# A change to a kernel

A Trainium2 kernel in Tile. Each change is traced through the code before it is run; then its result is given, and at the end why.

## The inputs

From the reference program:

~~~python
kernel_name = 'mk_perceiver_d1_seqx_r4_5a2f39'
~~~

The reference program's inputs, by name, type and shape:

~~~text
x: float32 [2, 256, 512]
ctx_2048: float32 [2, 4096, 512]
itok_BxS_0_1023: int32 [2, 256]
L0_xattn_W_kvc: float32 [512, 128]
L0_xattn_W_dq: float32 [512, 192]
L0_xattn_W_uq: float32 [192, 2048]
L0_xattn_W_qr: float32 [192, 1024]
L0_xattn_W_uk: float32 [128, 2048]
L0_xattn_W_kr: float32 [128, 64]
L0_xattn_W_uv: float32 [128, 2048]
L0_xattn_W_o: float32 [2048, 512]
L0_attn_Wq: float32 [512, 1024]
L0_attn_Wk: float32 [512, 512]
L0_attn_Wv: float32 [512, 512]
L0_attn_Wo: float32 [1024, 512]
L0_ffn_w_gate: float32 [1408, 512]
L0_ffn_w_up: float32 [1408, 512]
L0_ffn_w_down: float32 [512, 1408]
L0_ffn_up_reorder_index: int32 [512]
L0_ffn_down_reorder_index: int32 [1408]
~~~

## The kernel

This version passes the check below. Parts that the changes do not touch are left out, as marked.

~~~python
from contextlib import ExitStack
import numpy as np
import concourse.bass as bass
import concourse.tile as tile
from concourse import bass_utils, mybir
from concourse._compat import with_exitstack
F32 = mybir.dt.float32
F16 = mybir.dt.float16
BF = mybir.dt.bfloat16
I32 = mybir.dt.int32
AF = mybir.ActivationFunctionType
ALU = mybir.AluOpType
AX = mybir.AxisListType
PSUM = bass.MemoryType.PSUM
DRAM = bass.MemoryType.DRAM
B, S, D = 2, 256, 512
LK = 4096
H1, HD1, KVC, QC, RD = 16, 128, 128, 192, 64
HD = 64
FI = 1408
NW = 9
NT = B * S // 128
NM = FI // 128
WS = 64.0
IWS = 1.0 / 64.0
NEG = -1e30
SC1 = float(1.0 / np.sqrt(np.float32(HD1 + RD)))
NBUF = dict(L=2, Q=1, QA=1, M=4, R=4, OC=2, NA=2, G=3, ST=4, V=5, FA=2, FB=4, U=4)
PBUF = dict(acc=2, sc=2, tr=2, mm=2)
@with_exitstack
def tile_perceiver_block(
    ctx: ExitStack,
    tc: tile.TileContext,
    x: bass.AP,
    ctxT: bass.AP,
    ipk: bass.AP,
    seg8_in: bass.AP,
    segr_in: bass.AP,
    wdq: bass.AP,
    wuqT: bass.AP,
    wukT: bass.AP,
    wuvT: bass.AP,
    wo1: bass.AP,
    wqr: bass.AP,
    wkvp: bass.AP,
    wqkv: bass.AP,
    wo2: bass.AP,
    wgu: bass.AP,
    wd: bass.AP,
    cs_k: bass.AP,
    cpk: bass.AP,
    out: bass.AP,
):
    nc = tc.nc
    act, dve, pool, pe, sp = nc.scalar, nc.vector, nc.gpsimd, nc.tensor, nc.sync
    cst = ctx.enter_context(tc.tile_pool(name="cst", bufs=1))
    wk = ctx.enter_context(tc.tile_pool(name="wk", bufs=1))
    sm = ctx.enter_context(tc.tile_pool(name="sm", bufs=3))
    dr = ctx.enter_context(tc.tile_pool(name="dr", bufs=1, space=DRAM))
    ps = ctx.enter_context(tc.tile_pool(name="ps", bufs=2, space=PSUM))
    tab = dr.tile([B * LK, 224], F32, name="tab")
    tabs = dr.tile([B * 256, 224], F32, name="tabs")
    gd = dr.tile([NT * 128, NW, 224], F32, name="gd")
    def T(cls, shape, dt, name):
        return wk.tile(shape, dt, name=name, tag=cls, bufs=NBUF[cls])
    def P(cls, shape, dt, name):
        return ps.tile(shape, dt, name=name, tag=cls, bufs=PBUF[cls])
    def C(shape, dt, name):
        return cst.tile(shape, dt, name=name)
    def Z(shape, dt, name):
        return sm.tile(shape, dt, name=name)
    def split(hi, lo, src, scale=1.0):
        act.activation(hi, src, AF.Copy, scale=scale)
        if scale == 1.0:
            dve.tensor_sub(lo, src, hi)
        else:
            dve.scalar_tensor_tensor(lo, src, scale, hi, ALU.mult, ALU.subtract)
    def mm3(acc, ahi, alo, bhi, blo, first, last):
        pe.matmul(acc, ahi, bhi, start=first, stop=False)
        pe.matmul(acc, ahi, blo, start=False, stop=False)
        pe.matmul(acc, alo, bhi, start=False, stop=last)
    def merge(main, *fills):
        fills = [[f, n, 0.0] for f, n in fills]
        for _ in main:
            for f in fills:
                f[2] += f[1]
                while f[2] >= 1.0:
                    f[2] -= 1.0
                    next(f[0], None)
    def drain(*gens):
        for g in gens:
            for _ in g:
                pass
    seg8 = T("V", [128, 16], I32, "seg8")
    sp.dma_start(seg8, seg8_in)
    ipk_s = C([128, NT + 4 + NM], I32, "ipk_s")
    segr = T("V", [1, B * S], I32, "segr")
    sp.dma_start(segr, segr_in)
    sp.dma_start(ipk_s, ipk)
    wkvp_s = T("OC", [128, 1088], F32, "wkvp_s")
    sp.dma_start(wkvp_s, wkvp)
    cp = C([128, 840], F32, "cp")
    act.dma_start(cp, cpk)
    segq, ui, di = ipk_s[:, 0:NT], ipk_s[:, NT:NT + 4], ipk_s[:, NT + 4:NT + 4 + NM]
    ident, tri, iota = cp[:, 0:128], cp[:, 128:256], cp[:, 256:384]
    csq = cp[:, 384:640].rearrange("p (t s d) -> p t s d", t=2, s=2)
    hotf, offm = cp[:, 640:768], cp[:, 768:840]
    xs = [C([128, D], F32, f"xs{t}") for t in range(NT)]
    id16 = C([128, 128], F16, "id16")
    dve.tensor_copy(id16, ident)
    mhalf = C([128, 1], F32, "mhalf")
    pool.memset(mhalf, -0.5)
    hot = C([128, 128], BF, "hot")
    dve.tensor_copy(hot, hotf)
    segmx = C([1, 1], F32, "segmx")
    dve.tensor_reduce(segmx, segr, AX.X, ALU.max)
    nblk = C([1, 1], I32, "nblk")
    dve.tensor_scalar(nblk, segmx, 1.0 / 256.0, 0.5 + 1.0 / 512.0, ALU.mult, ALU.add)
    gi = C([128, NT], I32, "gi")
    dve.tensor_scalar(gi, segq, -8.0, 0.0, ALU.add, ALU.max)
    gis = C([128, NT], I32, "gis")
    dve.tensor_scalar(gis[:, 0:2], gi[:, 0:2], 247.0, None, ALU.min)
    dve.tensor_scalar(gis[:, 2:4], gi[:, 2:4], 247.0, 256.0, ALU.min, ALU.add)
    dve.tensor_scalar(gi[:, 2:4], gi[:, 2:4], float(LK), None, ALU.add)
    dl = T("U", [128, 16], F32, "dl")
    dve.tensor_scalar(dl, seg8, 8.0, None, ALU.min)
# ... lines 127 to 140 left out
    act.copy(wkv[:, :, 128:192], pw[:, 0:256].rearrange("p (k r) -> p k r", r=64))
    def rope(dst, src, tt, nh, a=None, b=None):
        s3 = src.rearrange("p (h d) -> p h d", d=64)
        if a is None:
# ... lines 145 to 147 left out
        b3 = b[:, 0:nh * 64].rearrange("p (h d) -> p h d", d=64)
        cos = tt[:, 0:1, :].broadcast_to([128, nh, 64])
        sin = tt[:, 1:2, :].broadcast_to([128, nh, 64])
        dve.tensor_mul(a3, s3, cos)
        dve.tensor_mul(b3[:, :, 0:32], s3[:, :, 32:64], sin[:, :, 0:32])
        dve.tensor_mul(b3[:, :, 32:64], s3[:, :, 0:32], sin[:, :, 32:64])
        pool.tensor_add(dst, a[:, 0:nh * 64], b[:, 0:nh * 64])
    def table_block(dst, b, cols, rows, room=None):
        if room is None:
            ct = T("M", [128, 4, 256], F32, "ct")
            cs = T("U", [128, 2, 2, RD], F32, "cs")
            tbs = [T("FA", [128, 224], F32, "tb") for _ in range(2)]
            ra, kf = T("V", [128, 2, 2, 64], F32, "ra"), T("FB", [128, 2, 64], F32, "kf")
        else:
            big = T(room, [128, 2112], F32, "tblk")
            ct = big[:, 0:1024].rearrange("p (k s) -> p k s", k=4)
            cs = big[:, 1024:1280].rearrange("p (a b d) -> p a b d", a=2, b=2)
            tbs = [big[:, 1280 + i * 224:1504 + i * 224] for i in range(2)]
            ra = big[:, 1728:1984].rearrange("p (a b d) -> p a b d", a=2, b=2)
            kf = big[:, 1984:2112].rearrange("p (a d) -> p a d", a=2)
        sp.dma_start(ct, ctxT[b].rearrange("(k p) s -> p k s", p=128)[:, :, cols])
        act.dma_start(cs, cs_k[cols, :, :].rearrange("(t p) s d -> p t s d", p=128))
        for kt in range(2):
            pt = P("mm", [128, 512], F32, "pt")
            for k in range(4):
                pe.matmul(pt[:, 0:192], ct[:, k, kt * 128:(kt + 1) * 128], wkv[:, k, :],
                          start=(k == 0), stop=(k == 3))
            tb = tbs[kt]
            act.copy(tb[:, 0:128], pt[:, 0:128])
            rope(kf[:, kt], pt[:, 128:192], cs[:, kt], 1, ra[:, kt, 0], ra[:, kt, 1])
            th = tb.bitcast(F16)
            dve.tensor_copy(th[:, 256:384].rearrange("p (a d) -> p a d", a=2), kf[:, kt, None, :].broadcast_to([128, 2, RD]))
            dve.tensor_sub(th[:, 384:448], kf[:, kt], th[:, 256:320])
            sp.dma_start(dst[rows(kt), :], tb)
    for b in range(B):
        table_block(tabs, b, slice(0, 256), lambda kt: slice(b * 256 + kt * 128, b * 256 + (kt + 1) * 128))
    for t in range(NT):
        sp.dma_start(xs[t], x[t * 128:(t + 1) * 128, :])
    def norm(src, dst):
        st = Z([128, 6], F32, "bn")
        dve.bn_stats(st, src)
        mv = Z([128, 2], F32, "mv")
        dve.bn_aggr(mv, st)
        ve = Z([128, 1], F32, "ve")
        dve.tensor_scalar(ve, mv[:, 1:2], 1e-5, None, ALU.add)
        rs = Z([128, 1], F32, "rs")
        pool.tensor_tensor(rs, ve, mhalf, ALU.pow)
        dve.tensor_scalar(dst, src, mv[:, 0:1], rs, ALU.subtract, ALU.mult)
    def transpose_split(src, hi, lo):
        pt = P("tr", [128, 512], F32, "ptr")
        for k in range(4):
            pe.transpose(pt[:, k * 128:(k + 1) * 128], src[:, k * 128:(k + 1) * 128], ident)
        split(hi, lo, pt.rearrange("p (k t) -> p k t", k=4))
    wql = T("Q", [128, 6, 1024], F16, "wql")
    wdqh, wdql, wqrh, wqrl = wql[:, 0], wql[:, 1], wql[:, 2:4], wql[:, 4:6]
    st = T("ST", [128, 1024], F32, "wst")
    sp.dma_start(st.rearrange("p (k c) -> p k c", k=4), wdq.rearrange("(k p) c -> p k c", p=128))
    split(wdqh, wdql, st, WS)
    qc = T("G", [128, 3, 512], F16, "qc")
    qc1h, qc1l, qc2 = qc[:, 0], qc[:, 1], qc[:, 2]
    def q_latent(b):
        pq = P("mm", [128, 512], F32, "pq")
        xhl = [T("V", [128, 2, 4, 128], F16, f"xhl{t}") for t in range(2)]
# ... lines 211 to 214 left out
        for t in range(2):
            for c in range(2):
                for k in range(4):
                    w = slice(k * 256 + c * 128, k * 256 + c * 128 + 128)
                    o = slice(c * 256 + t * 128, c * 256 + t * 128 + 128)
                    mm3(pq[:, o], wdqh[:, w], wdql[:, w], xhl[t][:, 0, k, :], xhl[t][:, 1, k, :], k == 0, k == 3)
        cc = slice(b * 256, (b + 1) * 256)
        split(qc1h[:, cc], qc1l[:, cc], pq[:, 0:256], IWS)
        act.activation(qc2[:, cc], pq[:, 256:512], AF.Copy, scale=IWS)
        dve.scalar_tensor_tensor(qc2[64:128, cc], pq[64:128, 256:512], IWS, qc2[64:128, cc], ALU.mult, ALU.subtract)
    Ahl = T("QA", [128, 2, 2, 16, 128], F16, "Ahl")
    Ah, Al = Ahl[:, 0], Ahl[:, 1]
    def a_heads(h4):
        wq_s = T("ST", [128, 4, 256], F32, "wq_s")
        sp.dma_start(wq_s, wuqT[:, h4 * 4:h4 * 4 + 4, :])
        wk_s = T("FA", [128, 4, 128], F32, "wk_s")
        sp.dma_start(wk_s, wukT[:, h4 * 4:h4 * 4 + 4, :])
        for c in range(2):
            pa = P("acc", [128, 512], F32, "pa")
            for h in range(4):
                pe.matmul(pa[:, h * 128:(h + 1) * 128], wq_s[:, h, c * 128:(c + 1) * 128], wk_s[:, h, :],
                          start=True, stop=True)
            split(Ah[:, c, h4 * 4:h4 * 4 + 4, :].rearrange("p h c -> p (h c)"),
                  Al[:, c, h4 * 4:h4 * 4 + 4, :].rearrange("p h c -> p (h c)"), pa, WS)
    for b in range(B):
        q_latent(b)
    for h4 in range(4):
        a_heads(h4)
    for k in range(2):
        st = T("ST", [128, 1024], F32, "wst")
        sp.dma_start(st, wqr[k * 128:(k + 1) * 128, :])
        split(wqrh[:, k, :], wqrl[:, k, :], st, WS)
    nb = nc.values_load(nblk[0:1, 0:1], min_val=0, max_val=LK // 256)
    def gather(src, idx):
        Gs = [T("L", [128, 2, NW * 224], F32, "Gt") for _ in range(2)]
        for t in range(NT):
            pool.indirect_dma_start(out=Gs[t // 2][:, t % 2], out_offset=None, in_=src,
                                    in_offset=bass.IndirectOffsetOnAxis(ap=idx[:, t:t + 1], axis=0))
        for t in range(NT):
            pool.dma_start(gd[t * 128:(t + 1) * 128].rearrange("p w c -> p (w c)"), Gs[t // 2][:, t % 2])
    with tc.If(nb > 1) as far:
        for b in range(B):
            table_block(tab, b, slice(0, 256), lambda kt: slice(b * LK + kt * 128, b * LK + (kt + 1) * 128), "L")
        with tc.For_i(1, nb, 1) as j:
            for b in range(B):
                table_block(tab, b, bass.ds(j * 256, 256),
                            lambda kt: bass.ds(j * 256 + b * LK + kt * 128, 128), "L")
        gather(tab, gi)
    with far.Else():
        gather(tabs, gis)
    def q_rope(tt, qs):
        c = slice(tt * 128, tt * 128 + 128)
        for n in range(2):
            w = slice(n * 512, (n + 1) * 512)
            pr = P("acc", [128, 512], F32, "pr")
            pe.matmul(pr, qc1h[:, c], wqrh[:, 0, w], start=True, stop=False)
            pe.matmul(pr, qc1l[:, c], wqrh[:, 0, w], start=False, stop=False)
            pe.matmul(pr, qc1h[:, c], wqrl[:, 0, w], start=False, stop=False)
            pe.matmul(pr, qc2[:, c], wqrh[:, 1, w], start=False, stop=False)
            pe.matmul(pr, qc2[:, c], wqrl[:, 1, w], start=False, stop=True)
            qf = T("V", [128, 512], F32, "qf")
            rope(qf, pr, csq[:, tt % 2], 8)
# ... lines 277 to 280 left out
    def q_rope_t(qs, qrS):
        for h8 in range(2):
            pt = P("tr", [128, 8, 128], F16, "ptq")
            for h in range(8):
                pe.transpose(pt[:, h, :], qs[:, h8 * 8 + h].rearrange("p a d -> p (a d)"), id16)
            act.copy(qrS[:, :, h8 * 8:h8 * 8 + 8].rearrange("p t h -> p h t"), pt)
            yield
    def q_nope(tt, qkh, qkl):
        cc = slice(tt * 128, (tt + 1) * 128)
        for h4 in range(4):
            pk = P("mm", [128, 4, 128], F32, "pk")
            for h in range(4):
                hh = h4 * 4 + h
                o = pk[:, h, :]
                pe.matmul(o, Ah[:, 0, hh, :], qc1h[:, cc], start=True, stop=False)
                pe.matmul(o, Ah[:, 0, hh, :], qc1l[:, cc], start=False, stop=False)
                pe.matmul(o, Al[:, 0, hh, :], qc1h[:, cc], start=False, stop=False)
                pe.matmul(o, Ah[:, 1, hh, :], qc2[:, cc], start=False, stop=False)
                pe.matmul(o, Al[:, 1, hh, :], qc2[:, cc], start=False, stop=True)
            split(qkh[:, :, h4 * 4:h4 * 4 + 4].rearrange("p t h -> p h t"),
                  qkl[:, :, h4 * 4:h4 * 4 + 4].rearrange("p t h -> p h t"), pk, IWS)
            yield
    Bh = T("L", [128, 16, 512], F16, "Bh")
    Bl = T("L", [128, 16, 512], F16, "Bl")
    def b_heads():
        for h2 in range(8):
            wv_s = T("FB", [128, 2, 128], F32, "wv_s")
            sp.dma_start(wv_s, wuvT[:, h2 * 2:h2 * 2 + 2, :])
            wo_s = T("NA", [128, 2, 512], F32, "wo_s")
            sp.dma_start(wo_s, wo1[:, h2 * 2:h2 * 2 + 2, :])
            for h in range(2):
                pb = P("sc", [128, 512], F32, "pb")
                pe.matmul(pb, wv_s[:, h, :], wo_s[:, h, :], start=True, stop=True)
                split(Bh[:, h2 * 2 + h, :], Bl[:, h2 * 2 + h, :], pb, WS)
            yield
    qrS = [None] * NT
    qkhl = [None] * NT
    def queries():
        qs = [None] * NT
        for tt in range(NT + 1):
            if tt < NT:
                qs[tt] = T("ST", [128, 16, 2, 64], F16, "qs")
                qkhl[tt] = T("M", [128, 2, 128, 16], F16, f"qkhl{tt}")
                yield from q_rope(tt, qs[tt])
                yield from q_nope(tt, qkhl[tt][:, 0], qkhl[tt][:, 1])
            if tt >= 1:
                qrS[tt - 1] = T("R", [128, 128, 16], F16, f"qrS{tt - 1}")
                yield from q_rope_t(qs[tt - 1], qrS[tt - 1])
    kts, nats, ocs = {}, {}, {}
    def x_keys(tt):
        gt = gd[tt * 128:(tt + 1) * 128]
        kn = T("ST", [128, 2, 128, NW], F16, "kn")
        kr = T("ST", [128, 2, 128, NW], F16, "kr")
        kt = [kn[:, 0], kn[:, 1], kr[:, 0], kr[:, 1]]
        kts[tt] = kt
        Gs = []
        for w3 in range(3):
            Gs.append(T("G", [128, 3, 224], F32, "Gp"))
            sp.dma_start(Gs[w3], gt[:, w3 * 3:w3 * 3 + 3, :])
        yield
        for w3 in range(3):
            o = slice(w3 * 3, w3 * 3 + 3)
            G = Gs[w3]
            GH = G.bitcast(F16)
            pt = P("tr", [128, 3, 128], F32, "ptk")
            for w in range(3):
                pe.transpose(pt[:, w, :], G[:, w, 0:128], ident)
            split(kt[0][:, :, o].rearrange("p q w -> p w q"), kt[1][:, :, o].rearrange("p q w -> p w q"), pt)
            pr = P("tr", [128, 2, 3, 128], F16, "ptr2")
            for a in range(2):
                for w in range(3):
                    pe.transpose(pr[:, a, w, :], GH[:, w, 256 + a * 64:384 + a * 64], id16)
            act.copy(kr[:, :, :, o].rearrange("p a q w -> p a w q"), pr)
            yield
    def x_nat(tt, half):
        nat = T("NA", [72, 8, 128], F32, "nat")
        g0 = tt * 128 + half * 64
        for q in range(8):
            sp.dma_start(nat[q * NW:(q + 1) * NW, :, :],
                         gd[g0 + q:g0 + 64:8, :, 0:128].rearrange("g w c -> w g c"))
        nats[tt, half] = nat
    def x_scores(tt, g4):
        kth, ktl, krh, krl = kts[tt]
        qh, ql, qr = qkhl[tt][:, 0], qkhl[tt][:, 1], qrS[tt]
        pc = P("sc", [128, 4, 72], F32, "pc")
        pm = slice(tt * 32, tt * 32 + 8)
        for i in range(4):
            g = g4 * 4 + i
            q = slice(g * 8, g * 8 + 8)
            f = lambda a: a[:, q, :].rearrange("p a b -> p (a b)")
            o = pc[:, i, :]
            pe.matmul(o, f(qh), f(kth), start=True, stop=False)
            pe.matmul(o, f(qh), f(ktl), start=False, stop=False)
            pe.matmul(o, f(ql), f(kth), start=False, stop=False)
            pe.matmul(o, f(qr), f(krh), start=False, stop=False)
            pe.matmul(o, f(qr)[64:128], f(krl)[64:128], start=False, stop=False)
            pe.matmul(o, hot[pm, :], mk[pm, g].rearrange("p q w -> p (q w)"), start=False, stop=True)
        mx = Z([128, 4], F32, "mx")
        su = Z([128, 4], F32, "su")
        rc = Z([128, 4], F32, "rc")
        p = T("U", [128, 4, 72], F32, "p")
        dve.tensor_reduce(mx, pc, AX.X, ALU.max)
        dve.tensor_scalar(mx, mx, -SC1, None, ALU.mult)
        for i in range(4):
            act.activation(p[:, i, :], pc[:, i, :], AF.Exp, scale=SC1, bias=mx[:, i:i + 1], accum_out=su[:, i:i + 1])
        dve.reciprocal(rc, su)
        pool.tensor_mul(p, p, rc[:, :, None].broadcast_to([128, 4, 72]))
        return p
    def x_values(tt, g4, p):
        nat = nats[tt, g4 // 2]
        och, ocl = ocs[tt][:, 0], ocs[tt][:, 1]
        pt = P("tr", [72, 4, 128], F32, "ptp")
        for i in range(4):
            pe.transpose(pt[:, i, :], p[:, i, :], ident)
        pT = T("V", [72, 4, 128], F32, "pT")
        act.copy(pT, pt)
        po = P("mm", [128, 4, 128], F32, "po")
        for i in range(4):
            pe.matmul(po[:, i, :], nat[:, (g4 % 2) * 4 + i, :], pT[:, i, :], start=True, stop=True)
        v = po.rearrange("p g (q h) -> p (g q) h", h=16)
        cols = slice(g4 * 32, (g4 + 1) * 32)
        split(och[:, :, cols].rearrange("p h t -> p t h"), ocl[:, :, cols].rearrange("p h t -> p t h"), v)
    def x_out(tt):
        och, ocl = ocs[tt][:, 0], ocs[tt][:, 1]
        acc = P("acc", [128, 512], F32, "acc")
        for h in range(16):
            mm3(acc, och[:, h, :], ocl[:, h, :], Bh[:, h, :], Bl[:, h, :], h == 0, h == 15)
            if h % 2 == 1 and h < 15:
                yield
        dve.scalar_tensor_tensor(xs[tt], acc, IWS, xs[tt], ALU.mult, ALU.add)
        yield
    def x_attn():
        po = iter(())
        pk = x_keys(0)
        drain(pk)
        for tt in range(NT):
            ocs[tt] = T("OC", [128, 2, 16, 128], F16, f"oc{tt}")
            pk = x_keys(tt + 1) if tt + 1 < NT else iter(())
            prev = None
            for g4 in range(5):
                if g4 % 2 == 0 and g4 < 4:
                    x_nat(tt, g4 // 2)
                p = x_scores(tt, g4) if g4 < 4 else None
                next(po, None)
                next(po, None)
                yield
                if prev is not None:
                    x_values(tt, g4 - 1, prev)
                if g4 >= 1:
                    next(pk, None)
                prev = p
                yield
            drain(po, pk)
            po = x_out(tt)
        for _ in po:
            yield
    def index_counts(ix, n, name):
        hi = Z([128, NM], I32, "ixh")
        lo = Z([128, NM], I32, "ixl")
        dve.tensor_scalar(hi[:, 0:n], ix, 7, None, ALU.arith_shift_right)
        dve.tensor_scalar(lo[:, 0:n], ix, 127, None, ALU.bitwise_and)
        hf = Z([128, NM], F32, "ixhf")
        lf = Z([128, NM], F32, "ixlf")
        dve.tensor_copy(hf[:, 0:n], hi[:, 0:n])
        dve.tensor_copy(lf[:, 0:n], lo[:, 0:n])
        pc = P("tr", [128, NM], F32, "pcnt")
        for a in range(n):
            oa = Z([128, NM], F16, "oa")
            ob = T("FB", [128, 128], F16, "ob")
            dve.tensor_scalar(oa[:, 0:n], iota[:, 0:n], hf[:, a:a + 1], None, ALU.is_equal)
            dve.tensor_scalar(ob, iota, lf[:, a:a + 1], None, ALU.is_equal)
            pe.matmul(pc[:, 0:n], ob, oa[:, 0:n], start=(a == 0), stop=(a == n - 1))
        cnt = C([128, n], F32, f"cnt{name}")
        dve.tensor_copy(cnt, pc[:, 0:n])
        cov = C([128, n], F32, f"cov{name}")
        dve.tensor_scalar(cov, cnt, 1.0, None, ALU.min)
        bc = C([128, n, 128], BF, f"bc{name}")
        for a0 in range(0, n, 4):
            m = min(4, n - a0)
            pb = P("tr", [128, 4, 128], F32, "pbc")
            for a in range(m):
                pe.transpose(pb[:, a, :], cov[:, a0 + a:a0 + a + 1].broadcast_to([128, 128]), ident)
            act.copy(bc[:, a0:a0 + m, :], pb[:, 0:m, :])
        return cnt, cov, bc.rearrange("p a i -> p (a i)")
    def quantize(r, w, rws, n):
        m = T("FB", [128, n], BF, "qm")
        if rws is None:
            act.activation(m, w, AF.Abs, scale=float(2 ** 20))
        else:
            k = Z([128, 1], F32, "rws20")
            dve.tensor_scalar(k, rws, float(2 ** 20), None, ALU.mult)
            act.activation(m, w, AF.Abs, scale=k)
        dve.tensor_scalar(m, m, 1.5 * 2 ** 14, None, ALU.max)
        if rws is None:
            dve.tensor_add(w, w, m)
        else:
            dve.scalar_tensor_tensor(w, w, rws, m, ALU.mult, ALU.add)
        pool.tensor_sub(r, w, m)
    def row_scale(w, mask, ws, rws):
        pool.tensor_mul(w, w, mask)
        dve.tensor_reduce(ws, w, AX.X, ALU.max, apply_absolute_value=True)
        dve.tensor_scalar(ws, ws, 1.0 / 448.0, None, ALU.mult)
        dve.reciprocal(rws, ws)
# ... lines 484 to 486 left out
    def quant_gu():
        cw["cntu"], cw["covu"], cw["mu"] = index_counts(ui, 4, "u")
        cw["cntd"], cw["covd"], cw["md"] = index_counts(di, NM, "d")
        dve.tensor_scalar(cw["cntu"], cw["cntu"], 0.25, None, ALU.mult)
        dve.tensor_scalar(cw["cntd"], cw["cntd"], 1.0 / 16.0, None, ALU.mult)
        Wq = cw["Wq"] = [T("Q", [128, 4, FI], F16, "Wq0"), None]
        w1 = T("QA", [128, 4 * FI + 2 * FI], F16, "Wq1")
        Wq[1] = w1[:, 0:4 * FI].rearrange("p (k c) -> p k c", k=4)
        cw["row"] = w1[:, 4 * FI:6 * FI].bitcast(F32)
        yield
        ws_, rr = {}, {}
        def load(m):
            w = ws_[m] = T("FA", [128, 2, D], F32, "wrow")
            pool.indirect_dma_start(out=w.rearrange("p i c -> p (i c)"), out_offset=None, in_=wgu,
                                    in_offset=bass.IndirectOffsetOnAxis(ap=di[:, m:m + 1], axis=0))
        load(0)
        load(1)
        for j in range(2 * NM + 2):
            if j >= 2:
                m, i = divmod(j - 2, 2)
                pt = P("tr", [128, 4, 128], F16, "ptw")
                for k in range(4):
                    pe.transpose(pt[:, k, :], rr[j - 2][:, k * 128:(k + 1) * 128], id16)
                act.copy(Wq[i][:, :, m * 128:(m + 1) * 128], pt)
            if j < 2 * NM:
                m, i = divmod(j, 2)
                w = ws_[m][:, i]
                ws = wsgu[:, i, m:m + 1]
                rws = Z([128, 1], F32, "rws")
                row_scale(w, cw["mu"], ws, rws)
                rr[j] = T("FB", [128, D], F16, "wr")
                quantize(rr[j], w, rws, D)
                if i == 1:
                    dve.tensor_mul(wsgu[:, 1, m:m + 1], wsgu[:, 1, m:m + 1], cw["covd"][:, m:m + 1])
                    if m + 2 < NM:
                        load(m + 2)
            yield
# ... lines 524 to 527 left out
        def flush():
            r, o, m0, m1 = pend.pop(0)
            pt = P("tr", [128, 4, 128], F16, "ptd")
            for m in range(m1 - m0):
                pe.transpose(pt[:, m, :], r[:, m * 128:(m + 1) * 128], id16)
            for m in range(m0, m1):
                act.activation(Wd[:, m, o * 128:(o + 1) * 128], pt[:, m - m0, :], AF.Copy, scale=cw["cntd"][:, m:m + 1])
# ... lines 535 to 549 left out
    def rows_bc(dst, cols):
        n = len(cols)
        pb = P("tr", [128, 512], F32, "prb")
        for i, c in enumerate(cols):
            pe.transpose(pb[:, i * 128:(i + 1) * 128], c.broadcast_to([128, 128]), ident)
        act.copy(dst, pb[:, 0:n * 128])
    Wc = {}
    def load_wqkv():
        for n in (2, 0, 1, 3):
            W = Wc[n] = T("M", [128, 2, 4, 512], F16, f"Wc{n}")
            for k in range(2):
                st = T("ST", [128, 2, 512], F32, "wst")
                sp.dma_start(st, wqkv[k * 256:(k + 1) * 256, n * 512:(n + 1) * 512].rearrange("(a p) c -> p a c", p=128))
                split(W[:, 0, k * 2:k * 2 + 2, :], W[:, 1, k * 2:k * 2 + 2, :], st, WS)
                yield
    def load_wo():
        Wo = Wc["o"] = T("L", [128, 2, 8, 512], F16, "Wo")
        for k in range(4):
            st = T("ST", [128, 2, 512], F32, "wst")
            sp.dma_start(st, wo2[k * 256:(k + 1) * 256, :].rearrange("(a p) c -> p a c", p=128))
            split(Wo[:, 0, k * 2:k * 2 + 2, :], Wo[:, 1, k * 2:k * 2 + 2, :], st, WS)
            yield
    qTs, kTs, vxs, ys = {}, {}, {}, {}
    def s_proj(b):
# ... lines 574 to 577 left out
        for t in range(2):
# ... lines 579 to 584 left out
            for n in (2, 0, 1, 3):
                W = Wc[n]
# ... lines 587 to 599 left out
                if n == 2:
                    split(kT[:, 0, :, tc_], kT[:, 1, :, tc_], pt)
                else:
                    f = lambda i: qT[:, i, n * 2:n * 2 + 2, :, tc_].rearrange("p j r t -> p (j r) t")
                    split(f(0), f(1), pt)
    def s_core(b):
        qT, kT, vx = qTs[b], kTs[b], vxs[b]
        y = ys[b] = [T("R", [128, 16, 64], F32, f"y{t}") for t in range(2)]
        prev = None
        def scores(kv):
            j, half = divmod(kv, 2)
            rows = slice(half * 64, half * 64 + 64)
            s0 = P("sc", [128, 2, 256], F32, "s0")
            s1 = P("mm", [128, 2, 128], F32, "s1")
            for kc, s_, q0 in ((0, s0, 0), (1, s1, 128)):
                kk = slice(kc * 128, kc * 128 + 128)
                mm3(s_, kT[rows, 0, j, kk], kT[rows, 1, j, kk], qT[rows, 0, j, :, q0:], qT[rows, 1, j, :, q0:], True, True)
            e = T("G", [128, 768], F32, "e")
            e0 = e[:, 0:512].rearrange("p (r t) -> p r t", r=2)
            e1 = e[:, 512:768].rearrange("p (r t) -> p r t", r=2)
            act.activation(e0, s0, AF.Tanh, scale=1.0 / 800.0)
            act.activation(e1, s1, AF.Tanh, scale=1.0 / 800.0)
            act.activation(e, e, AF.Exp, scale=50.0)
            tb_ = tri[:, None, :].broadcast_to([128, 2, 128])
            pool.tensor_mul(e0[:, :, 0:128], e0[:, :, 0:128], tb_)
            pool.tensor_mul(e1, e1, tb_)
            return e0, e1
        def values(kv, e0, e1):
            po = P("tr", [128, 2, 2, 66], F32, "po2")
            for r in range(2):
                pe.matmul(po[:, 0, r, :], e0[:, r, 0:128], vx[:, 0, kv, :], start=True, stop=True)
                pe.matmul(po[:, 1, r, :], e0[:, r, 128:256], vx[:, 0, kv, :], start=True, stop=False)
                pe.matmul(po[:, 1, r, :], e1[:, r, :], vx[:, 1, kv, :], start=False, stop=True)
            rc = Z([128, 2, 2], F32, "rc2")
            dve.reciprocal(rc, po[:, :, :, 64])
            for t in range(2):
                dve.tensor_mul(y[t][:, kv * 2:kv * 2 + 2, :], po[:, t, :, 0:64], rc[:, t, :, None].broadcast_to([128, 2, 64]))
# ... lines 637 to 643 left out
    def s_out(b):
        Wo = Wc["o"]
        for t in range(2):
# ... lines 647 to 655 left out
            for c in range(8):
                mm3(acc, yT[:, 0, c, :], yT[:, 1, c, :], Wo[:, 0, c, :], Wo[:, 1, c, :], c == 0, c == 7)
                if c % 2 == 1:
                    yield
            dve.scalar_tensor_tensor(xs[b * 2 + t], acc, IWS, xs[b * 2 + t], ALU.mult, ALU.add)
    def ffn(b):
        Wq, Wd = cw["Wq"], cw["Wd"]
        sx = Z([128, 2], F32, "sx")
        fp = T("ST", [128, 1024], F32, "fp")
        qx = fp[:, 0:512].bitcast(F16).rearrange("p (k t) -> p k t", k=4)
        sxb, mx = fp[:, 512:768], fp[:, 768:1024]
        for t in range(2):
            xn = T("V", [128, D], F32, "xn3")
            norm(xs[b * 2 + t], xn)
            rsx = Z([128, 1], F32, "rsx")
            row_scale(xn, cw["mu"], sx[:, t:t + 1], rsx)
            r = T("FB", [128, D], F16, "xr")
            quantize(r, xn, rsx, D)
            yield
            pt = P("tr", [128, 4, 128], F16, "ptx")
            for k in range(4):
                pe.transpose(pt[:, k, :], r[:, k * 128:(k + 1) * 128], id16)
            dve.tensor_tensor(qx[:, :, t * 128:(t + 1) * 128], pt, cw["cntu"][:, :, None].broadcast_to([128, 4, 128]), ALU.mult)
            yield
        sx4 = Z([128, 2], F32, "sx4")
        dve.tensor_scalar(sx4, sx, 4.0, None, ALU.mult)
        rows_bc(sxb, [sx4[:, t:t + 1] for t in range(2)])
        tT = [T("M", [128, 6, 256], F32, f"tT{i}") for i in range(2)]
        for m in range(NM):
            pg = P("mm", [128, 2, 256], F32, "pg")
            for i in range(2):
# ... lines 687 to 694 left out
            if m in (5, NM - 1):
                red = tT[m // 6][:, 0:m % 6 + 1, :].rearrange("p m t -> p t m")
                if m == 5:
                    dve.tensor_reduce(mx, red, AX.X, ALU.max, apply_absolute_value=True)
                else:
                    m2 = T("U", [128, 256], F32, "tmx2")
                    dve.tensor_reduce(m2, red, AX.X, ALU.max, apply_absolute_value=True)
                    dve.tensor_tensor(mx, mx, m2, ALU.max)
            yield
        pm = P("tr", [128, 2, 128], F32, "pm")
        for t in range(2):
            pe.transpose(pm[:, t, :], mx[:, t * 128:(t + 1) * 128], ident)
        stt = Z([128, 2], F32, "stt")
        dve.tensor_reduce(stt, pm, AX.X, ALU.max, apply_absolute_value=True)
        dve.tensor_scalar(stt, stt, 1.0 / 448.0, None, ALU.mult)
        rst = Z([128, 2], F32, "rst")
        dve.reciprocal(rst, stt)
        rsb = T("G", [128, 256], F32, "rsb")
        rows_bc(rsb, [rst[:, t:t + 1] for t in range(2)])
        yield
        qt = T("OC", [128, NM, 256], F16, "qtT")
        for m0 in range(0, NM, 2):
            n = min(2, NM - m0)
            v = T("V", [128, 2, 256], F32, "qv")
            dve.tensor_tensor(v[:, 0:n], tT[m0 // 6][:, m0 % 6:m0 % 6 + n, :], rsb[:, None, :].broadcast_to([128, n, 256]), ALU.mult)
            quantize(qt[:, m0:m0 + n, :].rearrange("p m t -> p (m t)"), v[:, 0:n].rearrange("p m t -> p (m t)"), None, n * 256)
            yield
        wsdb = cw["wsdb"]
        for t in range(2):
            acc = P("acc", [128, 512], F32, "accd")
            for m in range(NM):
                pe.matmul(acc, qt[:, m, t * 128:(t + 1) * 128], Wd[:, m, :], start=(m == 0), stop=(m == NM - 1))
            fs = Z([128, 1], F32, "fs")
            dve.tensor_tensor(fs, stt[:, t:t + 1], sx[:, t:t + 1], ALU.mult)
            dve.tensor_scalar(fs, fs, 32.0, None, ALU.mult)
            o = T("V", [128, D], F32, "ob")
            dve.scalar_tensor_tensor(o, acc, fs, wsdb, ALU.mult, ALU.mult)
            dve.tensor_add(o, o, xs[b * 2 + t])
            sp.dma_start(out[(b * 2 + t) * 128:(b * 2 + t + 1) * 128, :], o)
            yield
    qs_, bh = queries(), b_heads()
    for _ in range(12):
        next(qs_)
    merge(qs_, (bh, 0.5))
    drain(bh)
    qgu = quant_gu()
    wqg = load_wqkv()
    merge(x_attn(), (qgu, 0.5))
    drain(qgu)
    drain(wqg)
    qd, wog = quant_d(), load_wo()
    merge(s_proj(0), (wog, 0.5))
    drain(wog)
    merge(s_core(0), (s_proj(1), 0.6), (qd, 0.7))
    drain(qd)
    cw["wsdb"] = mkt[:, 0:512]
    rows_bc(cw["wsdb"], [wsd[:, o:o + 1] for o in range(4)])
    f0, f1, o0 = ffn(0), ffn(1), s_out(0)
    next(o0)
    merge(s_core(1), (o0, 0.7))
    drain(o0)
    merge(s_out(1), (f0, 1.0))
    merge(f0, (f1, 0.5))
    drain(f0, f1)
def layout(i):
    c = np.ascontiguousarray
    i = {k: np.asarray(v) for k, v in i.items()}
    f = np.float32
    a = {}
    a["x"] = c(i["x"]).reshape(B * S, D)
    a["ctxT"] = c(np.transpose(i["ctx_2048"], (0, 2, 1)))
    seg = i["itok_BxS_0_1023"].reshape(B * S)
    u, d = i["L0_ffn_up_reorder_index"], i["L0_ffn_down_reorder_index"]
    a["ipk"] = c(np.concatenate([seg.reshape(NT, 128).T, u.reshape(4, 128).T, d.reshape(NM, 128).T], 1))
    s8 = np.zeros((NT, 32, 16), seg.dtype)
    s8[:, :8] = seg.reshape(NT, 16, 8).transpose(0, 2, 1)
    a["seg8"] = s8.reshape(128, 16)
    a["segr"] = seg.reshape(1, B * S)
    w = i["L0_xattn_W_dq"]
    a["wdq"] = c(np.concatenate([w, w[:, 128:192]], 1))
    w = i["L0_xattn_W_uq"].reshape(QC, H1, HD1).transpose(2, 1, 0)
    a["wuqT"] = c(np.concatenate([w, w[:, :, 128:192]], 2))
    a["wukT"] = c(i["L0_xattn_W_uk"].reshape(KVC, H1, HD1).transpose(2, 1, 0))
    a["wuvT"] = c(i["L0_xattn_W_uv"].reshape(KVC, H1, HD1).transpose(2, 1, 0))
    a["wo1"] = c(i["L0_xattn_W_o"].reshape(H1, HD1, D).transpose(1, 0, 2))
    w = i["L0_xattn_W_qr"]
    a["wqr"] = c(np.concatenate([w, w[128:192]], 0))
    w = i["L0_xattn_W_kvc"]
    a["wkvp"] = c(np.concatenate([w.T, w.reshape(4, 128, KVC).transpose(1, 0, 2).reshape(128, 512),
                                  i["L0_xattn_W_kr"]], 1))
    head = np.array([4 * j + 2 * half + r for j in range(4) for r in range(2) for half in range(2)])
    cols = (head[:, None] * HD + np.arange(HD)[None, :]).reshape(-1)
    a["wqkv"] = c(np.concatenate([i["L0_attn_Wq"][:, cols], i["L0_attn_Wk"], i["L0_attn_Wv"]], 1))
    a["wo2"] = c(i["L0_attn_Wo"])
    a["wgu"] = c(np.concatenate([i["L0_ffn_w_gate"], i["L0_ffn_w_up"]], 1))
    a["wd"] = c(i["L0_ffn_w_down"])
    inv = f(1.0) / np.power(f(10000.0), np.arange(32, dtype=f) / f(32)).astype(f)
    ang = np.arange(LK, dtype=f)[:, None] * inv[None, :]
    cos, sin = np.cos(ang).astype(f), np.sin(ang).astype(f)
    cs = np.stack([np.concatenate([cos, cos], 1), np.concatenate([-sin, sin], 1)], 1)
    a["cs_k"] = c(cs)
    cp = np.zeros((128, 840), f)
# ... lines 797 to 805 left out
def kernel(**inputs):
# ... lines 807 to 811 left out
    for name, a in layout(inputs).items():
        arrays[f"in_{name}"] = a
        args.append(nc.dram_tensor(f"in_{name}", a.shape, mybir.dt.from_np(a.dtype), kind="ExternalInput").ap())
    args.append(nc.dram_tensor("out_0", (B * S, D), F32, kind="ExternalOutput").ap())
# ... lines 816 to 820 left out
~~~

## The check

Each version is built for the chip and then run in the instruction-level simulator with its race detector on. The run must end, and the outputs must be finite and agree with the reference within bounds. A version can fail by a data race, a semaphore race, a deadlock, NaN or inf, wrong values, a read of memory that it has not written, or a refusal by the build. The simulator fills memory that was never written with NaN and refuses most reads of bytes that still belong to an earlier tile. Tile gives a tile its slot at its first write; tiles of one tag take their slots in the order in which the code first writes them, while other ready work may be reordered; a deadlock over slots is found when the kernel is built. The race detector takes semaphore waits and drains, with what follows from them, as order. Queue order serves between TensorE's matmuls and transposes, except in the row-tile case below; on another engine it does not order a compute instruction's write after an earlier compute instruction's read, whatever the distance. It also counts as data races, when nothing orders them, two engines on one PSUM bank and 32-partition quadrant, reads included; two matmuls from different row tiles of one tiling mode into one bank and quadrant; and two Pool instructions in which different Q7 cores both read or both write the same 16 partitions, the cores being counted from each operand's start partition. A wait on an engine's compute instruction covers its earlier compute instructions. Most reads of SBUF or PSUM bytes last written under another tensor's name are refused, padding included.

## Change 1, to the kernel above

~~~diff
--- before.py
+++ after.py
@@ -25,7 +25,7 @@
 IWS = 1.0 / 64.0
 NEG = -1e30
 SC1 = float(1.0 / np.sqrt(np.float32(HD1 + RD)))
-NBUF = dict(L=2, Q=1, QA=1, M=4, R=4, OC=2, NA=2, G=3, ST=4, V=5, FA=2, FB=4, U=4)
+NBUF = dict(L=2, Q=1, QA=1, M=4, R=4, OC=2, NA=2, G=1, ST=6, V=4, FA=2, FB=4, U=4)
 PBUF = dict(acc=2, sc=2, tr=2, mm=2)
 @with_exitstack
 def tile_perceiver_block(
@@ -37,8 +37,7 @@
     seg8_in: bass.AP,
     segr_in: bass.AP,
     wdq: bass.AP,
-    wuqT: bass.AP,
-    wukT: bass.AP,
+    wuqk: bass.AP,
     wuvT: bass.AP,
     wo1: bass.AP,
     wqr: bass.AP,
@@ -60,7 +59,7 @@
     ps = ctx.enter_context(tc.tile_pool(name="ps", bufs=2, space=PSUM))
     tab = dr.tile([B * LK, 224], F32, name="tab")
     tabs = dr.tile([B * 256, 224], F32, name="tabs")
-    gd = dr.tile([NT * 128, NW, 224], F32, name="gd")
+    gd = dr.tile([NT * 128, NW, KVC], F32, name="gd")
     def T(cls, shape, dt, name):
         return wk.tile(shape, dt, name=name, tag=cls, bufs=NBUF[cls])
     def P(cls, shape, dt, name):
@@ -99,12 +98,14 @@
     sp.dma_start(ipk_s, ipk)
     wkvp_s = T("OC", [128, 1088], F32, "wkvp_s")
     sp.dma_start(wkvp_s, wkvp)
-    cp = C([128, 840], F32, "cp")
-    act.dma_start(cp, cpk)
+    cp = C([128, 640], F32, "cp")
+    act.dma_start(cp, cpk[:, 0:640])
+    cp2 = T("U", [128, 200], F32, "cp2")
+    act.dma_start(cp2, cpk[:, 640:840])
     segq, ui, di = ipk_s[:, 0:NT], ipk_s[:, NT:NT + 4], ipk_s[:, NT + 4:NT + 4 + NM]
     ident, tri, iota = cp[:, 0:128], cp[:, 128:256], cp[:, 256:384]
     csq = cp[:, 384:640].rearrange("p (t s d) -> p t s d", t=2, s=2)
-    hotf, offm = cp[:, 640:768], cp[:, 768:840]
+    hotf, offm = cp2[:, 0:128], cp2[:, 128:200]
     xs = [C([128, D], F32, f"xs{t}") for t in range(NT)]
     id16 = C([128, 128], F16, "id16")
     dve.tensor_copy(id16, ident)
@@ -159,12 +160,12 @@
             tbs = [T("FA", [128, 224], F32, "tb") for _ in range(2)]
             ra, kf = T("V", [128, 2, 2, 64], F32, "ra"), T("FB", [128, 2, 64], F32, "kf")
         else:
-            big = T(room, [128, 2112], F32, "tblk")
+            big = T(room, [128, 1984], F32, "tblk")
             ct = big[:, 0:1024].rearrange("p (k s) -> p k s", k=4)
             cs = big[:, 1024:1280].rearrange("p (a b d) -> p a b d", a=2, b=2)
             tbs = [big[:, 1280 + i * 224:1504 + i * 224] for i in range(2)]
-            ra = big[:, 1728:1984].rearrange("p (a b d) -> p a b d", a=2, b=2)
-            kf = big[:, 1984:2112].rearrange("p (a d) -> p a d", a=2)
+            ra = big[:, None, 1728:1856].rearrange("p o (b d) -> p o b d", b=2).broadcast_to([128, 2, 2, 64])
+            kf = big[:, 1856:1984].rearrange("p (a d) -> p a d", a=2)
         sp.dma_start(ct, ctxT[b].rearrange("(k p) s -> p k s", p=128)[:, :, cols])
         act.dma_start(cs, cs_k[cols, :, :].rearrange("(t p) s d -> p t s d", p=128))
         for kt in range(2):
@@ -200,8 +201,8 @@
         split(hi, lo, pt.rearrange("p (k t) -> p k t", k=4))
     wql = T("Q", [128, 6, 1024], F16, "wql")
     wdqh, wdql, wqrh, wqrl = wql[:, 0], wql[:, 1], wql[:, 2:4], wql[:, 4:6]
-    st = T("ST", [128, 1024], F32, "wst")
-    sp.dma_start(st.rearrange("p (k c) -> p k c", k=4), wdq.rearrange("(k p) c -> p k c", p=128))
+    st = T("R", [128, 1024], F32, "wst")
+    act.dma_start(st.rearrange("p (k c) -> p k c", k=4), wdq.rearrange("(k p) c -> p k c", p=128))
     split(wdqh, wdql, st, WS)
     qc = T("G", [128, 3, 512], F16, "qc")
     qc1h, qc1l, qc2 = qc[:, 0], qc[:, 1], qc[:, 2]
@@ -225,10 +226,10 @@
     Ahl = T("QA", [128, 2, 2, 16, 128], F16, "Ahl")
     Ah, Al = Ahl[:, 0], Ahl[:, 1]
     def a_heads(h4):
-        wq_s = T("ST", [128, 4, 256], F32, "wq_s")
-        sp.dma_start(wq_s, wuqT[:, h4 * 4:h4 * 4 + 4, :])
-        wk_s = T("FA", [128, 4, 128], F32, "wk_s")
-        sp.dma_start(wk_s, wukT[:, h4 * 4:h4 * 4 + 4, :])
+        wqk = T("M", [128, 4, 384], F32, "wqk")
+        sp.dma_start(wqk[:, :, 0:320], wuqk[:, h4 * 4:h4 * 4 + 4, :])
+        pool.tensor_copy(wqk[:, :, 320:384], wqk[:, :, 256:320])
+        wq_s, wk_s = wqk[:, :, 128:384], wqk[:, :, 0:128]
         for c in range(2):
             pa = P("acc", [128, 512], F32, "pa")
             for h in range(4):
@@ -241,24 +242,25 @@
     for h4 in range(4):
         a_heads(h4)
     for k in range(2):
-        st = T("ST", [128, 1024], F32, "wst")
+        st = T("R", [128, 1024], F32, "wst")
         sp.dma_start(st, wqr[k * 128:(k + 1) * 128, :])
         split(wqrh[:, k, :], wqrl[:, k, :], st, WS)
     nb = nc.values_load(nblk[0:1, 0:1], min_val=0, max_val=LK // 256)
+    Gs = [T("L", [128, 2, NW, 224], F32, "Gt") for _ in range(2)]
+    Gts = [Gs[t // 2][:, t % 2] for t in range(NT)]
     def gather(src, idx):
-        Gs = [T("L", [128, 2, NW * 224], F32, "Gt") for _ in range(2)]
         for t in range(NT):
-            pool.indirect_dma_start(out=Gs[t // 2][:, t % 2], out_offset=None, in_=src,
+            pool.indirect_dma_start(out=Gts[t].rearrange("p w c -> p (w c)"), out_offset=None, in_=src,
                                     in_offset=bass.IndirectOffsetOnAxis(ap=idx[:, t:t + 1], axis=0))
         for t in range(NT):
-            pool.dma_start(gd[t * 128:(t + 1) * 128].rearrange("p w c -> p (w c)"), Gs[t // 2][:, t % 2])
+            pool.dma_start(gd[t * 128:(t + 1) * 128], Gts[t][:, :, 0:KVC])
     with tc.If(nb > 1) as far:
         for b in range(B):
-            table_block(tab, b, slice(0, 256), lambda kt: slice(b * LK + kt * 128, b * LK + (kt + 1) * 128), "L")
+            table_block(tab, b, slice(0, 256), lambda kt: slice(b * LK + kt * 128, b * LK + (kt + 1) * 128), "M")
         with tc.For_i(1, nb, 1) as j:
             for b in range(B):
                 table_block(tab, b, bass.ds(j * 256, 256),
-                            lambda kt: bass.ds(j * 256 + b * LK + kt * 128, 128), "L")
+                            lambda kt: bass.ds(j * 256 + b * LK + kt * 128, 128), "M")
         gather(tab, gi)
     with far.Else():
         gather(tabs, gis)
@@ -300,18 +302,27 @@
             split(qkh[:, :, h4 * 4:h4 * 4 + 4].rearrange("p t h -> p h t"),
                   qkl[:, :, h4 * 4:h4 * 4 + 4].rearrange("p t h -> p h t"), pk, IWS)
             yield
-    Bh = T("L", [128, 16, 512], F16, "Bh")
-    Bl = T("L", [128, 16, 512], F16, "Bl")
-    def b_heads():
-        for h2 in range(8):
-            wv_s = T("FB", [128, 2, 128], F32, "wv_s")
-            sp.dma_start(wv_s, wuvT[:, h2 * 2:h2 * 2 + 2, :])
-            wo_s = T("NA", [128, 2, 512], F32, "wo_s")
-            sp.dma_start(wo_s, wo1[:, h2 * 2:h2 * 2 + 2, :])
-            for h in range(2):
-                pb = P("sc", [128, 512], F32, "pb")
-                pe.matmul(pb, wv_s[:, h, :], wo_s[:, h, :], start=True, stop=True)
-                split(Bh[:, h2 * 2 + h, :], Bl[:, h2 * 2 + h, :], pb, WS)
+    Bs = [None, None]
+    def b_heads(part):
+        Bs[part] = T("L", [128, 2, 8, 512], F16, f"B{part}")
+        Bh, Bl = Bs[part][:, 0], Bs[part][:, 1]
+        ws = {}
+        def load(h):
+            hh = part * 8 + h
+            if h % 2 == 0:
+                ws["v"] = T("U", [128, 2, 128], F32, "wv_s")
+                sp.dma_start(ws["v"], wuvT[:, hh:hh + 2, :])
+            w = T("V", [128, 512], F32, "wo_s")
+            sp.dma_start(w, wo1[:, hh, :])
+            ws[h] = ws["v"][:, h % 2], w
+        load(0)
+        load(1)
+        for h in range(8):
+            pb = P("sc", [128, 512], F32, "pb")
+            pe.matmul(pb, ws[h][0], ws[h][1], start=True, stop=True)
+            if h + 2 < 8:
+                load(h + 2)
+            split(Bh[:, h, :], Bl[:, h, :], pb, WS)
             yield
     qrS = [None] * NT
     qkhl = [None] * NT
@@ -328,19 +339,13 @@
                 yield from q_rope_t(qs[tt - 1], qrS[tt - 1])
     kts, nats, ocs = {}, {}, {}
     def x_keys(tt):
-        gt = gd[tt * 128:(tt + 1) * 128]
         kn = T("ST", [128, 2, 128, NW], F16, "kn")
         kr = T("ST", [128, 2, 128, NW], F16, "kr")
         kt = [kn[:, 0], kn[:, 1], kr[:, 0], kr[:, 1]]
         kts[tt] = kt
-        Gs = []
-        for w3 in range(3):
-            Gs.append(T("G", [128, 3, 224], F32, "Gp"))
-            sp.dma_start(Gs[w3], gt[:, w3 * 3:w3 * 3 + 3, :])
-        yield
         for w3 in range(3):
             o = slice(w3 * 3, w3 * 3 + 3)
-            G = Gs[w3]
+            G = Gts[tt][:, o, :]
             GH = G.bitcast(F16)
             pt = P("tr", [128, 3, 128], F32, "ptk")
             for w in range(3):
@@ -357,7 +362,7 @@
         g0 = tt * 128 + half * 64
         for q in range(8):
             sp.dma_start(nat[q * NW:(q + 1) * NW, :, :],
-                         gd[g0 + q:g0 + 64:8, :, 0:128].rearrange("g w c -> w g c"))
+                         gd[g0 + q:g0 + 64:8].rearrange("g w c -> w g c"))
         nats[tt, half] = nat
     def x_scores(tt, g4):
         kth, ktl, krh, krl = kts[tt]
@@ -404,33 +409,44 @@
         och, ocl = ocs[tt][:, 0], ocs[tt][:, 1]
         acc = P("acc", [128, 512], F32, "acc")
         for h in range(16):
-            mm3(acc, och[:, h, :], ocl[:, h, :], Bh[:, h, :], Bl[:, h, :], h == 0, h == 15)
+            Bp = Bs[h // 8]
+            mm3(acc, och[:, h, :], ocl[:, h, :], Bp[:, 0, h % 8, :], Bp[:, 1, h % 8, :], h == 0, h == 15)
             if h % 2 == 1 and h < 15:
                 yield
         dve.scalar_tensor_tensor(xs[tt], acc, IWS, xs[tt], ALU.mult, ALU.add)
         yield
     def x_attn():
-        po = iter(())
-        pk = x_keys(0)
-        drain(pk)
+        bh = [b_heads(0), b_heads(1)]
+        for tt in range(3):
+            drain(x_keys(tt))
+        x_nat(0, 0)
+        po, pk = iter(()), iter(())
         for tt in range(NT):
             ocs[tt] = T("OC", [128, 2, 16, 128], F16, f"oc{tt}")
-            pk = x_keys(tt + 1) if tt + 1 < NT else iter(())
             prev = None
+            if tt == 1:
+                pk = x_keys(3)
             for g4 in range(5):
-                if g4 % 2 == 0 and g4 < 4:
-                    x_nat(tt, g4 // 2)
                 p = x_scores(tt, g4) if g4 < 4 else None
+                if tt < 2:
+                    next(bh[tt], None)
+                    next(pk, None)
                 next(po, None)
                 next(po, None)
                 yield
                 if prev is not None:
                     x_values(tt, g4 - 1, prev)
-                if g4 >= 1:
-                    next(pk, None)
+                if g4 == 0:
+                    x_nat(tt, 1)
+                if g4 == 2 and tt + 1 < NT:
+                    x_nat(tt + 1, 0)
+                if tt < 2 and g4 != 4:
+                    next(bh[tt], None)
                 prev = p
                 yield
-            drain(po, pk)
+            drain(pk, po)
+            if tt < 2:
+                drain(bh[tt])
             po = x_out(tt)
         for _ in po:
             yield
@@ -614,7 +630,7 @@
             for kc, s_, q0 in ((0, s0, 0), (1, s1, 128)):
                 kk = slice(kc * 128, kc * 128 + 128)
                 mm3(s_, kT[rows, 0, j, kk], kT[rows, 1, j, kk], qT[rows, 0, j, :, q0:], qT[rows, 1, j, :, q0:], True, True)
-            e = T("G", [128, 768], F32, "e")
+            e = T("ST", [128, 768], F32, "e")
             e0 = e[:, 0:512].rearrange("p (r t) -> p r t", r=2)
             e1 = e[:, 512:768].rearrange("p (r t) -> p r t", r=2)
             act.activation(e0, s0, AF.Tanh, scale=1.0 / 800.0)
@@ -669,7 +685,7 @@
             norm(xs[b * 2 + t], xn)
             rsx = Z([128, 1], F32, "rsx")
             row_scale(xn, cw["mu"], sx[:, t:t + 1], rsx)
-            r = T("FB", [128, D], F16, "xr")
+            r = T("V", [128, D], F16, "xr")
             quantize(r, xn, rsx, D)
             yield
             pt = P("tr", [128, 4, 128], F16, "ptx")
@@ -709,7 +725,7 @@
         dve.tensor_scalar(stt, stt, 1.0 / 448.0, None, ALU.mult)
         rst = Z([128, 2], F32, "rst")
         dve.reciprocal(rst, stt)
-        rsb = T("G", [128, 256], F32, "rsb")
+        rsb = sxb
         rows_bc(rsb, [rst[:, t:t + 1] for t in range(2)])
         yield
         qt = T("OC", [128, NM, 256], F16, "qtT")
@@ -732,11 +748,7 @@
             dve.tensor_add(o, o, xs[b * 2 + t])
             sp.dma_start(out[(b * 2 + t) * 128:(b * 2 + t + 1) * 128, :], o)
             yield
-    qs_, bh = queries(), b_heads()
-    for _ in range(12):
-        next(qs_)
-    merge(qs_, (bh, 0.5))
-    drain(bh)
+    drain(queries())
     qgu = quant_gu()
     wqg = load_wqkv()
     merge(x_attn(), (qgu, 0.5))
@@ -773,8 +785,7 @@
     w = i["L0_xattn_W_dq"]
     a["wdq"] = c(np.concatenate([w, w[:, 128:192]], 1))
     w = i["L0_xattn_W_uq"].reshape(QC, H1, HD1).transpose(2, 1, 0)
-    a["wuqT"] = c(np.concatenate([w, w[:, :, 128:192]], 2))
-    a["wukT"] = c(i["L0_xattn_W_uk"].reshape(KVC, H1, HD1).transpose(2, 1, 0))
+    a["wuqk"] = c(np.concatenate([i["L0_xattn_W_uk"].reshape(KVC, H1, HD1).transpose(2, 1, 0), w], 2))
     a["wuvT"] = c(i["L0_xattn_W_uv"].reshape(KVC, H1, HD1).transpose(2, 1, 0))
     a["wo1"] = c(i["L0_xattn_W_o"].reshape(H1, HD1, D).transpose(1, 0, 2))
     w = i["L0_xattn_W_qr"]
~~~

### Trace

1. The hunks in order:
- NBUF: G 3→1, ST 4→6, V 5→4.
- Arguments: `wuqk` replaces `wuqT` and `wukT`.
- `gd` narrows to 128 columns.
- `cp` is cut to 640 columns; `cp2` (tag U) holds the mask constants.
- `table_block` with a room: 1984 columns, one `ra` pair broadcast over two.
- The `wst` of wdq and wqr move to tag R.
- `a_heads`: one `wqk` tile in M plus a Pool copy of 64 columns.
- `Gs` (tag L) is created outside the If and stays alive; the rooms become M.
- `b_heads` is split into two parts, each an L tile `B0` or `B1`, staged in U and V.
- `x_keys` reads `Gts`; `x_nat` reads the narrow `gd`.
- `x_out` reads `Bs[h // 8]`; `x_attn` interleaves everything anew.
- `e` goes to ST, `xr` to V, `rsb` to `sxb`; the driver and layout follow.

2. Space. ST's largest printed tile is `kn`, 2*128*9*2 = 4608 bytes, so two more slots add 9216. G loses two slots of 3072 (6144), V loses one of 2048, and `cp` loses 800. The net is about +224 bytes per partition. The total cannot be formed with lines left out, and the growth is small. M stays at 8192 (`Wc`, `qkhl`); `tblk` is 7936 and `wqk` 6144, so both fit.

3. `wqk`: does every column have a writer? The DMA fills 0:320 (128 of uk, 192 of uq), and `pool.tensor_copy(wqk[:, :, 320:384], wqk[:, :, 256:320])` fills the rest. `wq_s` is 128:384, whose upper half is uq 128:192 twice, which is the old duplicated layout. Both operands are SBUF, legal for Pool.

4. `ra` broadcast: the indexed view `ra[:, kt, 0]` removes the zero-step dimension, leaving [128, 64] at 1728, and `ra[:, kt, 1]` is at 1792. The second `kt` reuses the first's bytes, and Tile tracks that dependency. `kf` at 1856:1984 is two 64-wide pieces inside the tile. Nothing fails here.

5. `Gs` and the If: both branches call `gather`, and each writes all four `Gts[t]` in full (9*224 columns) before the later reads. `gd` then takes `Gts[t][:, :, 0:KVC]`, shape [128, 9, 128] on both sides. `x_nat` reads all 128 columns. Closed by the two `gather` calls.

6. `x_keys`: could ST run out? Three drained calls take six tiles, equal to ST=6, after the `qs` tiles have been read by `q_rope_t`. `x_keys(3)` starts at tt=1, when all four `x_scores(0, ·)` have been traced, so `kn0` and `kr0` can be released.

7. `nat` slots: NA=2. `x_nat(0,0)`, then `x_nat(0,1)` at g4=0, then `x_nat(1,0)` at g4=2. At g4=2, `x_values(0,1)`, the last user of `nat(0,0)`, precedes it in the code. No cycle there.

8. L tags: `B0` needs `Gs[0]` freed, and its readers `x_keys(0)`, `x_keys(1)` are drained first. `B1` needs `Gs[1]` freed, hence `x_keys(3)`, whose steps are traced after the first split into `B1` at tt=1, g4=0. Does that lock? While `B1` waits, `pb(0)` and `pb(1)` hold both "sc" slots, so `x_scores(1,1)` waits too. `x_keys(3)` uses "tr", ST, ACT, DVE and PE only. The "tr" tile of `x_values(1,0)` between its steps depends on `x_scores(1,0)`, traced before the first `pb` of part 1. V at that point holds `wo` 2, 3 and 4, leaving one slot for `pT(1,0)`. `x_keys(3)` reaches w3=2 at g4=2 ahead of `x_values(1,1)`. So ready work frees `Gs[1]` and `B1` gets its slot. The printed lines show no cycle.

9. Is each row of `Bs[1]` written before `x_out(0)` reads it? `b_heads(1)` yields once per `h`, after the split of row `h`. In tt=1 there is one `next(bh[tt], None)` before the `po` steps and one after the yield, so:
- g4=0: row 0, `po` steps 1 and 2, row 1.
- g4=1: row 2, `po` steps 3 and 4, row 3.
- g4=2: row 4, `po` steps 5 and 6, row 5.
- g4=3: row 6, `po` steps 7 and 8, row 7.

10. `x_out(0)` yields after h = 1, 3, 5, 7, 9, 11, 13. Step 5 therefore runs h = 8, 9 (rows 0, 1 of `Bs[1]`), and step 6 runs 10, 11 (rows 2, 3). Both sets are written by then. Step 7 runs 12, 13 (rows 4, 5), with row 5 written at the end of g4=2. Step 8 runs h = 14 and 15, rows 6 and 7. Row 6 was written just before. Row 7 is written only by the eighth `next(bh[1])`, in `if tt < 2 and g4 != 4: next(bh[tt], None)` after the yield of g4=3.

11. Could something run the eighth step earlier? At tt=1 only those two lines advance `bh[1]`; the `drain(bh[tt])` comes after the g4 loop. `po` is `x_out(0)`, set at the end of tt=0, and both `next(po, None)` lines run at every g4 from 0. `merge` steps the quant generator, not `bh`. So `mm3(... Bp[:, 0, h % 8, :], Bp[:, 1, h % 8, :] ...)` with h=15 reads `B1[:, 0, 7]` and `B1[:, 1, 7]` ahead of their first write in program order.

12. What are those bytes? `B1` sits in an L slot last holding a `Gt` tile of 16128 bytes. Row 7 high is bytes 7168 to 8192, written last as `Gt`; row 7 low is 15360 to 16384, partly `Gt` and, beyond 16128, outside that `Gt`. Tile derives dependencies from accesses in trace order, so the matmul gets no wait on the later split; instead the split waits on the matmul. The read meets another tile's data on every schedule.

13. Remaining places, briefly. `e` in ST has 3072 bytes and follows the other ST users. `rsb = sxb` overwrites a view last needed in the `m` loop; its readers are partly left out, so nothing is claimed for them. `xr` in V is 1024 bytes.

14. Weighing: the read of row 7 in `x_out(0)` is certain and independent of scheduling; the slot chain of step 8 is the only other concern and closes. The forecast is a refused read of bytes not yet written under `B1`, with NaN or wrong sums only if that refusal were absent.

Verdict before the run: it reads memory that it has not written, or goes out of bounds (chance of passing: 4 in 100).

### Result

The version read memory that it had not written, or went out of bounds.

~~~text
RuntimeError: Attempt to read data for sbuf tensor B1_1882 (id: 231) accessed memory that's potentially conflicting with
  - Gt_467 (line 64, id: 74)
~~~

## Trying a fix

Steps 9 to 11 found it: B1_1882 is the part-1 tile from `b_heads`, and the eighth `x_out(0)` step reads its row 7 before `next(bh[1])` writes it. Gt_467 is the former L tile. Delaying that step supplies the write without advancing another `pb`.

~~~diff
--- before.py
+++ after.py
@@ -433,5 +433,6 @@
                     next(pk, None)
                 next(po, None)
-                next(po, None)
+                if g4 != 3:
+                    next(po, None)
                 yield
                 if prev is not None:
~~~

At tt=1 the `po` steps become 2, 2, 2, 1, 2. Step 7 reads rows 4 and 5 at g4=3; step 8 reads rows 6 and 7 at g4=4, after both splits. The last `next` finishes the generator. No tile or byte is added; `acc` and `oc0` live slightly longer, within two slots each. The slot chain for `B1` lies earlier and is unchanged. The main risk is a second fault in left-out or later lines. Chance of passing: 85 in 100.

The patched version passed the check.

The run confirms that the read of `B1` is gone and that no second fault shows; the patched version was not run on a chip. The patch cures the fault: both splits of row 7 are now traced before its `mm3`, so the matmul waits for them. The delay also touches `x_out(1)` and `x_out(2)`, which do not need it, and shifts one step of fill work to `g4=4`. Moving the later `next(bh[tt], None)` ahead of the `po` lines would also trace the write of row 7 before its read. It would trace the later `pb` and `wo_s` tiles earlier too, so the slot chain of step 8 would have to be counted again; that form was neither built nor run.

## Why change 1 failed

Tile takes dependencies in trace order: a read traced before the write gets no wait on it, and the later split waits on the matmul instead. A generator's write therefore has to be traced before the other generator's step that reads it.

The earlier kernel was protected by `drain(bh)` before `x_attn()`.

A chip would multiply stale bytes into x (not run): those of the gather and, for the last 128 columns of the low half, bytes past the end of that `Gt`.

The trace in hindsight. The forecast before the run was right, and steps 9 to 11 decided it. The byte ranges in step 12 recount.

One clause is false: step 13 says that `e` follows the other ST users, but `fp` in `ffn`, also tag ST, is traced after the last `e`. It has no part in this fault.

Step 8 argued without a full slot trace that no cycle exists; the run reaching the simulator settles that the build found none. The space total in step 2 could not be formed; the build accepted it. Step 13 left the `rsb = sxb` readers unsettled, being partly left out; the patched version has the same lines and passes. Step 14 named no second fault, and none showed.

To carry over. When a tile's producer and its consumer become interleaved generators, count both step by step through the last trip, and check that no step of the consumer is traced before the write that it reads, the final step included, which may do its work before its yield.
